# A change to a kernel

A Trainium2 kernel in raw Bass for eight cores. Each change is traced through the code before it is run; then its result is given, and at the end why.

## The inputs

The reference program's inputs, by name, type and shape, before any split over the cores:

~~~text
x: float32 [32, 256, 256]
ctx_1024: float32 [32, 256, 256]
itok_BxS2_4_31999: int32 [32, 256]
ctxb_2048x64: float32 [32, 256, 64]
L0_xattn_A: float32 [64, 64]
L0_xattn_Bmat: float32 [256, 64]
L0_xattn_Cmat: float32 [64, 256]
L0_xattn_W_in: float32 [256, 256]
L0_xattn_b_in: float32 [256]
L0_xattn_W_qkv: float32 [768, 256]
L0_xattn_b_qkv: float32 [768]
L0_xattn_W_o: float32 [256, 256]
L0_xattn_b_o: float32 [256]
L0_xattn_W_prog: float32 [256, 64]
L0_xattn_b_prog: float32 [256]
L0_xattn_g1: float32 [256]
L0_xattn_beta1: float32 [256]
L0_xattn_g2: float32 [256]
L0_xattn_beta2: float32 [256]
~~~

## The kernel

This version passes the check below. Parts that the changes do not touch are left out, as marked.

~~~python
from contextlib import ExitStack
import concourse.bass as bass
from concourse import mybir
F32 = mybir.dt.float32
F32R = mybir.dt.float32r
ALU = mybir.AluOpType
ACT = mybir.ActivationFunctionType
AX = mybir.AxisListType
P = 128
EPS = 1e-5
CORES = 8
def xattn_seq_kernel(nc, x, ctx_in, probs, wkvT, wqT, vectors, pack, rows, wprog, out):
    B, T, H = x.shape
    PR = probs.shape[2]
    S = PR
    HD = 32
    NH = H // HD
    NG = H // P
    NJ = P // HD
    NC = T // P
    SCALE = float(HD) ** -0.5
    TO = P // B
    NK = T // TO
    HV = HD + 1
    NS = 3
    assert TO == 32 and 2 * S == P and pack.shape[1] == 2 * NG * H + NG * S + H + S
    stack = ExitStack()
    with stack:
        def sb(name, shape, dt=F32):
            return stack.enter_context(nc.sbuf_tensor(name, shape, dt))
        def sem(name):
            return stack.enter_context(nc.semaphore(name))
        def sems(name, n):
            return [sem(f"{name}{i}") for i in range(n)]
        ident = sb("ident", [P, P])
# ... lines 36 to 38 left out
        sel_batch = sb("sel_batch", [P, B])
# ... lines 40 to 47 left out
        prob_part = sb("prob_part", [P, PR])
        prob_meanT = sb("prob_meanT", [PR, B, TO])
        wu_raw = sb("wu_raw", [P, NG, S])
        wu = sb("wu", [P, NG, S])
        bu = sb("bu", [P, 1])
        mod = sb("mod", [P, H])
        woT = packed[:, 0:NG * H].rearrange("p (k c) -> p k c", k=NG)
        win_nat = packed[:, NG * H:2 * NG * H].rearrange("p (m h) -> p m h", m=NG)
        bmat = packed[:, 2 * NG * H:2 * NG * H + NG * S].rearrange("p (m s) -> p m s", m=NG)
        c2 = packed[:, 2 * NG * H + NG * S:2 * NG * H + NG * S + H]
        aT2 = packed[:, 2 * NG * H + NG * S + H:]
        g1, beta1, bq, bk, bv, g2, beta2, b_in = [vecs[:, i] for i in range(8)]
# ... lines 60 to 69 left out
        neg_max = sb("neg_max", [P, NG, NC, P])
        neg_maxT = [sb(f"neg_maxT{i}", [P, NG, T], F32R) for i in range(2)]
# ... lines 72 to 79 left out
        oT_first = sb("oT_first", [P, NG, P])
# ... lines 81 to 87 left out
        out_sb = sb("out_sb", [P, 2, H])
        yu = sb("yu", [P, NK, B, TO])
        unit = [stack.enter_context(nc.psum_tensor(f"unit{i}", [P, 4, T], F32)) for i in range(NS)]
        bank = [stack.enter_context(nc.psum_tensor(f"bank{i}", [P, 2, T], F32)) for i in range(2)]
        flat0 = bank[0][:].rearrange("p a b -> p (a b)")
        values_v = flat0[:, 0:NH * HV].rearrange("p (h d) -> p h d", d=HV)
        u_bank = bank[1][S:P, 1, 0:P]
        turn_bank = bank[1][:, 0, :].rearrange("p (g t) -> p g t", g=NG)
        y_bank = [bank[1][:, 1, :]] + [unit[2][:, 2, :]] * (NK - 1)
        z_bank = unit[0][0:S, 0, 0:B]
        out_bank = [unit[1][:, 2 * i, :] for i in range(2)]
        late_mod = unit[2][:, 3, :]
        late_bu = unit[2][S:P, 2, 0:1]
        clock_bank = unit[2][P - HD:P, 0:2].rearrange("p a b -> p (a b)")
        consts_pool = sem("consts_pool")
        consts_dve = sem("consts_dve")
        ones_done = sem("ones_done")
        v_ones = sem("v_ones")
        c_loaded = sems("c_loaded", B)
# ... lines 107 to 114 left out
        pack_in = sem("pack_in")
# ... lines 116 to 132 left out
        turned_psum = sem("turned_psum")
        setup_psum = sem("setup_psum")
        probs_summed = sem("probs_summed")
        sel_zero = sem("sel_zero")
        cT_done = sem("cT_done")
        xT_done = sem("xT_done")
        k_done = sem("k_done")
        q_done = sem("q_done")
        v_done = sem("v_done")
        turned_done = sem("turned_done")
        setup_done = sem("setup_done")
        score_psum = sems("score_psum", 2)
        max_done = sem("max_done")
        logit_psum = sems("logit_psum", 2)
        exp_done = sem("exp_done")
        first_psum = sem("first_psum")
        first_max_done = sem("first_max_done")
        first_bias_done = sem("first_bias_done")
# ... lines 151 to 156 left out
        oT_psum = sem("oT_psum")
        oT_done = sem("oT_done")
# ... lines 159 to 173 left out
        u_psum = sem("u_psum")
        u_done = sem("u_done")
# ... lines 176 to 178 left out
        z_ready = sem("z_ready")
        y_ready = sem("y_ready")
        def wait(eng, s, value):
            if value > 0:
                eng.wait_ge(s, value)
        pairs = [("scores", 0, 0), ("scores", 0, 1), ("logits", 0, 0), ("scores", 1, 0), ("logits", 0, 1), ("scores", 1, 1),
                 ("logits", 1, 0), ("scores", 2, 0), ("logits", 1, 1), ("scores", 2, 1), ("logits", 2, 0), ("logits", 2, 1),
                 ("scores", 3, 0), ("scores", 3, 1), ("logits", 3, 0), ("logits", 3, 1)]
        def unit_number(what, s, g, u):
            return 2 * pairs.index((what, s, g)) + u
        def unit_of(what, s, g, u):
            return unit[unit_number(what, s, g, u) % NS]
        singles = [("context", 0), ("keys", 0), ("x", 0), ("queries", 0), ("context", 1), ("values", 0), ("keys", 1), ("x", 1),
                   ("turned", 0), ("queries", 1), ("context", 2), ("values", 1), ("turned", 1), ("x", 2), ("keys", 2),
                   ("context", 3), ("queries", 2), ("turned", 2), ("values", 2), ("x", 3), ("keys", 3), ("turned", 3),
                   ("queries", 3), ("first", 3), ("turned", 4), ("values", 3), ("turned", 5),
                   ("first values", 0), ("firstT", 3), ("turned", 6), ("setup", 0), ("turned", 7)]
        def bank_number(what, n):
            i = singles.index((what, n))
            if i < singles.index(("queries", 3)):
                return i % 2
            return 1 if what in ("first", "firstT", "setup") or (what, n) == ("turned", 5) else 0
        def bank_of(what, n):
            return bank[bank_number(what, n)]
        def bank_before(what, n):
            i = singles.index((what, n))
            same = [one for one in singles[:i] if bank_number(*one) == bank_number(what, n)]
            return same[-1] if same else None
        def single_read(what, n):
            return {"context": (cT_done, n + 1), "x": (xT_done, n + 1), "keys": (k_done, n + 1), "queries": (q_done, n + 1),
                    "values": (v_done, n + 1), "turned": (turned_done, n + 1), "setup": (setup_done, n + 1),
                    "first": (first_exp, 1), "firstT": (firstT_done, 1),
                    "first values": (o_done, 1)}[what]
        last_parts = [(slice(0, H // 2), out_bank[(NK - 1) % 2][:, 0:H // 2]), (slice(H // 2, H), turn_bank[:, 0])]
        block = stack.enter_context(nc.Block())
        @block.sync
        def _(sp):
            def load_c(b):
                sp.dma_start(c_in[:, b], ctx_in[b].rearrange("(c p) h -> p c h", p=P)).then_inc(c_loaded[b], 16)
            def load_x(b):
                sp.dma_start(x_in[:, b], x[b].rearrange("(c p) h -> p c h", p=P)).then_inc(x_loaded[b], 16)
            sp.dma_start(c_in[:, 0, 0], ctx_in[0, 0:P]).then_inc(c_first[0], 16)
            load_x(0)
            sp.dma_start(wkv[:, :, 0:H], wkvT[:, :, 0:H]).then_inc(wk_in, 16)
            sp.dma_start(wq[:], wqT).then_inc(wq_in, 16)
            load_c(1)
            sp.dma_start(wkv[:, :, H:2 * H], wkvT[:, :, H:2 * H]).then_inc(wv_in, 16)
            load_x(1)
            for b in range(2, B):
                load_c(b)
                load_x(b)
            sp.dma_start(packed[:], pack).then_inc(pack_in, 16)
            sp.dma_start(prob_in[:], probs.rearrange("b (k t) s -> (b k) t s", k=TO)).then_inc(progs_in, 16)
            sp.dma_start(wprogT[:], wprog).then_inc(progs_in, 16)
            sp.dma_start(row_in[:], rows.unsqueeze(0).broadcast_to([P, 2, H])).then_inc(rows_in, 16)
            for b in range(B):
                sp.dma_start(resid[TO * b:TO * b + TO], x[b].rearrange("(k t) h -> t k h", t=TO)).then_inc(resid_in, 16)
            for k in range(NK):
                sp.wait_ge(out_done, k + 1 + (k == NK - 1))
                sp.dma_start(out[:, TO * k:TO * k + TO], out_sb[:, k % 2]).then_inc(stored[k % 2], 16)
            for n in range(2):
                sp.wait_ge(stored[n], 16 * (NK // 2))
        @block.gpsimd
        def _(pool):
            pool.memset(ident[:], 0.0).then_inc(consts_pool, 1)
            pool.wait_ge(consts_pool, 1)
            pool.affine_select(out=ident[:], in_=ident[:], compare_op=ALU.not_equal, fill=1.0, base=0,
                               pattern=[[-1, P]], channel_multiplier=1).then_inc(consts_pool, 1)
            pool.memset(neg_max[:], 0.0).then_inc(consts_pool, 1)
            pool.wait_ge(consts_dve, 1)
            def deviations(b, first, moments, done):
                pool.wait_ge(moments, 1)
                pool.tensor_tensor(rstd1[:, b, first:first + 2], rstd1[:, b, first:first + 2], minus_half[:], ALU.pow)\
                    .then_inc(done, 1)
            def normalise(src, b, first, rstd, done):
                pool.wait_ge(rstd, 1)
                for c in range(NC):
                    m = first + c
                    last = pool.tensor_scalar(src[:, b, c], src[:, b, c], mv1[:, b, m, 0:1], rstd1[:, b, m:m + 1],
                                              ALU.subtract, ALU.mult)
                last.then_inc(done, 1)
            for b in range(B):
                deviations(b, 2, c_moments[b], c_rstd[b])
                if b == 0:
                    deviations(b, 0, x_moments[b], x_rstd[b])
                if b:
                    if b > 1:
                        normalise(c_in, b, 2, c_rstd[b], c_normed[b])
                    deviations(b, 0, x_moments[b], x_rstd[b])
                    normalise(x_in, b, 0, x_rstd[b], x_normed[b])
            pool.wait_ge(progs_in, 16 * 2)
            pool.tensor_tensor(prob_in[:, 0:4], prob_in[:, 0:4], prob_in[:, 4:8], ALU.add).then_inc(probs_summed, 1)
            pool.wait_ge(probs_summed, 1)
            pool.tensor_tensor(prob_in[:, 0:2], prob_in[:, 0:2], prob_in[:, 2:4], ALU.add).then_inc(probs_summed, 1)
            pool.wait_ge(probs_summed, 2)
            pool.tensor_tensor(prob_part[:], prob_in[:, 0], prob_in[:, 1], ALU.add).then_inc(probs_summed, 1)
            pool.wait_ge(rows_in, 16)
            pool.wait_ge(resid_in, 16 * B)
            pool.tensor_tensor(resid[:], resid[:], row_in[:, 0].unsqueeze(1).broadcast_to([P, NK, H]), ALU.add)\
                .then_inc(resid_pre, 1)
            for k in range(NK):
                pool.wait_ge(stats2_done, k + 1)
                pool.tensor_tensor(rstd2[:], rstd2[:], minus_half[:, 0:1], ALU.pow).then_inc(pool_pow2, 1)
                pool.wait_ge(norm2_done, k + 1)
                if k == 0:
                    pool.wait_ge(setup_done, 3)
                pool.tensor_tensor(resid[:, k], resid[:, k], mod[:], ALU.add).then_inc(base_done, 1)
        @block.scalar
        def _(act):
            act.dma_start(c_in[:, 0, 1], ctx_in[0, P:T]).then_inc(c_first[1], 16)
            act.dma_start(vecs[:], vectors).then_inc(vecs_in, 16)
            act.wait_ge(consts_dve, 2)
            act.activation(table_seed[:, 0:1], table_seed[:, 1:2], ACT.Exp)
            def context(b):
                act.wait_ge(vecs_in, 16)
                act.wait_ge(cT_psum, b + 1)
                for k in range(NG if b else 1):
                    last = act.activation(cnT[b % 2][:, k], bank_of("context", b)[:, k], ACT.Identity,
                                          scale=g1[:, k:k + 1], bias=beta1[:, k:k + 1])
                last.then_inc(cT_done, 1)
            def states(b):
                act.wait_ge(xT_psum, b + 1)
                for k in range(NG if b else 1):
                    last = act.activation(xnT[b % 2][:, k], bank_of("x", b)[:, k], ACT.Identity,
                                          scale=g1[:, k:k + 1], bias=beta1[:, k:k + 1])
                last.then_inc(xT_done, 1)
            def keys(b):
                act.wait_ge(k_psum, b + 1)
                for g in range(NG):
                    last = act.activation(kT[b][:, g], bank_of("keys", b)[:, g], ACT.Identity, bias=bk[:, g:g + 1])
                last.then_inc(k_done, 1)
            def queries(b):
                act.wait_ge(q_psum, b + 1)
                for g in range(NG):
                    last = act.activation(qT[b][:, g], bank_of("queries", b)[:, g], ACT.Identity, bias=bq[:, g:g + 1])
                last.then_inc(q_done, 1)
            def keep_values(b):
                act.wait_ge(v_psum, b + 1)
                act.wait_ge(v_ones, 1)
                for c in range(NC):
                    last = act.activation(v_aug[:, b, c, :, 0:HD],
                                          bank_of("values", b)[:, c].rearrange("p (h d) -> p h d", d=HD), ACT.Identity)
                last.then_inc(v_done, 1)
            def exponentials(s, g, u):
                act.wait_ge(logit_psum[u], 2 * (2 * s + g) + 2)
                act.activation(probs_exp[s][:, NJ * g + 2 * u:NJ * g + 2 * u + 2].rearrange("p j c t -> p (j c) t"),
                               unit_of("logits", s, g, u)[:], ACT.Exp, scale=SCALE).then_inc(exp_done, 1)
            def keep_maxima(s, g):
                act.wait_ge(turned_psum, 2 * s + g + 1)
                act.activation(neg_maxT[s % 2][:, g], bank_of("turned", 2 * s + g)[:, 0], ACT.Identity).then_inc(turned_done, 1)
            def turn_first():
                act.wait_ge(oT_psum, 1)
                for g in range(NG):
                    last = act.activation(oT_first[:, g], turn_bank[:, g], ACT.Identity, bias=bv[:, g:g + 1])
                last.then_inc(oT_done, 1)
            def first_exponentials():
                act.wait_ge(first_bias_done, 1)
                for g in range(NG):
                    last = act.activation(first_rows[:, g], bank_of("first", B - 1)[:, g], ACT.Exp,
                                          scale=SCALE, bias=first_bias[:, g:g + 1])
                last.then_inc(first_exp, 1)
            def keep_first():
                act.wait_ge(firstT_psum, 1)
                act.activation(first_probs[:].rearrange("p g c t -> p (g c) t"),
                               bank_of("firstT", B - 1)[:].rearrange("p a (c t) -> p (a c) t", t=P), ACT.Identity)\
                    .then_inc(firstT_done, 1)
            context(0)
# ... lines 346 to 368 left out
            exponentials(1, 1, 0)
            exponentials(1, 1, 1)
            first_exponentials()
            keep_values(3)
            exponentials(2, 0, 0)
            exponentials(2, 0, 1)
            keep_first()
            exponentials(2, 1, 0)
            exponentials(2, 1, 1)
            turn_first()
            keep_maxima(3, 0)
            for g in range(NG):
                for u in range(2):
                    exponentials(3, g, u)
            for t in range(1, T):
                act.wait_ge(z_ready, t)
                act.activation(yu[0:S, t // TO, :, t % TO], z_bank, ACT.Silu).then_inc(y_ready, 1)
        @block.vector
        def _(dve):
            dve.memset(minus_half[:], -0.5).then_inc(consts_dve, 1)
            dve.memset(table_seed[:], 0.0).then_inc(consts_dve, 1)
            dve.memset(ones[:], 1.0).then_inc(consts_dve, 1)
            dve.memset(sel_batch[:], 0.0).then_inc(sel_zero, 1)
            dve.wait_ge(sel_zero, 1)
            for b in range(B):
                dve.memset(sel_batch[TO * b:TO * b + TO, b:b + 1], 1.0 / T).then_inc(sel_zero, 1)
            dve.memset(v_aug[:, :, :, :, HD:HV], 1.0).then_inc(v_ones, 1)
            dve.memset(yu[0:S, 0, :, 0:1], 0.0).then_inc(y_ready, 1)
            dve.wait_ge(consts_dve, 3)
            dve.tensor_copy(ones_r[:], ones[:]).then_inc(ones_done, 1)
            def statistics(src, b, first, loaded, stat, moments):
                for c in range(NC):
                    dve.wait_ge(loaded[c % len(loaded)], 16)
                    ins = dve.bn_stats(stat1[:, b, first + c], src[:, b, c])
                ins.then_inc(stat, 1)
                dve.wait_ge(stat, 1)
                for c in range(NC):
                    ins = dve.bn_aggr(mv1[:, b, first + c], stat1[:, b, first + c])
                ins.then_inc(stat, 1)
                dve.wait_ge(stat, 2)
                dve.tensor_scalar(rstd1[:, b, first:first + 2], mv1[:, b, first:first + 2, 1], EPS, None, ALU.add)\
                    .then_inc(moments, 1)
            def context_statistics(b):
                statistics(c_in, b, 2, [c_loaded[b]] if b else c_first, c_stat[b], c_moments[b])
            def state_statistics(b):
                statistics(x_in, b, 0, [x_loaded[b]], x_stat[b], x_moments[b])
            def maximum(s, g, u):
                dve.wait_ge(score_psum[u], 2 * (2 * s + g) + 2)
                dve.wait_ge(consts_pool, 3)
                dve.tensor_reduce(neg_max[:, g, :, 2 * HD * u:2 * HD * u + 2 * HD:HD].rearrange("p c j -> p j c"),
                                  unit_of("scores", s, g, u)[:].rearrange("p (j c) t -> p j c t", c=NC),
                                  AX.X, ALU.max, negate=True).then_inc(max_done, 1)
            def keep_maxima(s, g):
                dve.wait_ge(turned_psum, 2 * s + g + 1)
                dve.tensor_copy(neg_maxT[s % 2][:, g], bank_of("turned", 2 * s + g)[:, 0]).then_inc(turned_done, 1)
            def normalise(src, b, first, rstd, done):
                dve.wait_ge(rstd, 1)
                for c in range(NC):
                    m = first + c
                    dve.tensor_scalar(src[:, b, c], src[:, b, c], mv1[:, b, m, 0:1], rstd1[:, b, m:m + 1],
                                      ALU.subtract, ALU.mult).then_inc(done, 1)
            context_statistics(0)
            state_statistics(0)
# ... lines 432 to 444 left out
            for g in range(NG):
                last = dve.tensor_scalar(qT[0][:, g], bank_of("queries", 0)[:, g], bq[:, g:g + 1], None, ALU.add)
            last.then_inc(q_done, 1)
            context_statistics(2)
            def divide_first():
                dve.wait_ge(o_psum, 2)
                dve.reciprocal(rinv[:], values_v[:, :, HD]).then_inc(dve_rinv, 1)
                dve.wait_ge(dve_rinv, 1)
                dve.tensor_tensor(o_sb[:], values_v[:, :, 0:HD], rinv[:].unsqueeze(2).broadcast_to([P, NH, HD]),
                                  ALU.mult).then_inc(o_done, 1)
            def divide(k):
                dve.wait_ge(later_psum, B * k)
                dve.reciprocal(rinv[:], values_v[:, :, HD]).then_inc(later_rinv, 1)
                dve.wait_ge(later_rinv, k)
                dve.tensor_tensor(o_sb[:], values_v[:, :, 0:HD], rinv[:].unsqueeze(2).broadcast_to([P, NH, HD]),
                                  ALU.mult).then_inc(later_o_done, 1)
            def keep_turned(k):
                dve.wait_ge(laterT_psum, NJ * k)
                dve.tensor_tensor(oT[:], turn_bank, bv.unsqueeze(2).broadcast_to([P, NG, P]), ALU.add).then_inc(laterT_done, 1)
            def setup_input():
                dve.wait_ge(setup_psum, 1)
                nat = bank_of("setup", 0)[:, 0, 0:NG * S].rearrange("p (k s) -> p k s", k=NG)
                for k in range(NG):
                    dve.tensor_scalar(wu[:, k], nat[:, k], g2[:, k:k + 1], None, ALU.mult)
                dve.tensor_copy(wu_raw[:], nat)
                dve.tensor_copy(prob_meanT[:], bank_of("setup", 0)[0:PR, 1, 0:B].unsqueeze(2).broadcast_to([PR, B, TO]))\
                    .then_inc(setup_done, 1)
            def setup_shift():
                dve.wait_ge(setup_psum, 2)
                dve.tensor_copy(bu[S:P, :], late_bu).then_inc(setup_done, 1)
            def setup_rows():
                dve.wait_ge(rows_in, 16)
                dve.tensor_tensor(mod[:], late_mod, row_in[:, 1], ALU.add).then_inc(setup_done, 1)
            def first_maximum():
                dve.wait_ge(first_psum, NJ)
                dve.tensor_reduce(first_max[:], bank_of("first", B - 1)[:], AX.X, ALU.max, negate=True)\
                    .then_inc(first_max_done, 1)
                dve.wait_ge(first_max_done, 1)
                dve.tensor_scalar(first_bias[:], first_max[:], SCALE, None, ALU.mult).then_inc(first_bias_done, 1)
            maximum(0, 0, 0)
            maximum(0, 0, 1)
# ... lines 486 to 493 left out
            maximum(1, 0, 1)
            keep_maxima(1, 0)
            maximum(1, 1, 0)
            maximum(1, 1, 1)
            keep_maxima(1, 1)
            maximum(2, 0, 0)
            maximum(2, 0, 1)
            first_maximum()
            keep_maxima(2, 0)
            maximum(2, 1, 0)
            maximum(2, 1, 1)
            keep_maxima(2, 1)
            setup_input()
            maximum(3, 0, 0)
            divide_first()
            maximum(3, 0, 1)
            maximum(3, 1, 0)
            maximum(3, 1, 1)
            def make_rows(k):
                dve.wait_ge(y_psum, B * (k + 1))
                dve.wait_ge(resid_pre, 1)
                dve.tensor_tensor(resid[:, k], y_bank[k], resid[:, k], ALU.add).then_inc(x1_done, 1)
                dve.wait_ge(x1_done, k + 1)
                dve.bn_stats(stat2[:], resid[:, k]).then_inc(dve_stat2, 1)
                dve.wait_ge(dve_stat2, k + 1)
                dve.bn_aggr(mv2[:], stat2[:]).then_inc(dve_mv2, 1)
                dve.wait_ge(dve_mv2, k + 1)
                dve.tensor_scalar(nmean2[:], mv2[:, 0:1], -1.0, None, ALU.mult)
                dve.tensor_scalar(rstd2[:], mv2[:, 1:2], EPS, None, ALU.add).then_inc(stats2_done, 1)
                if k == 0:
                    keep_maxima(B - 1, 1)
                dve.wait_ge(pool_pow2, k + 1)
                dve.tensor_scalar(xn2[:], resid[:, k], nmean2[:], rstd2[:], ALU.add, ALU.mult).then_inc(norm2_done, 1)
            def make_input(k):
                if k == 0:
                    setup_shift()
                dve.wait_ge(x2T_psum, NJ * (k + 1))
                dve.tensor_copy(xn2T[:], turn_bank).then_inc(x2T_done, 1)
                dve.wait_ge(u_psum, 2 * (k + 1))
                dve.tensor_scalar(yu[S:P, k].rearrange("p b t -> p (b t)"), u_bank, bu[S:P, :], None, ALU.add)\
                    .then_inc(u_done, 1)
            def output(k):
                dve.wait_ge(out_psum, B * (k + 1))
                dve.wait_ge(base_done, k + 1)
                wait(dve, stored[k % 2], 16 * (k // 2))
                dve.tensor_tensor(out_sb[:, k % 2], out_bank[k % 2], resid[:, k], ALU.add).then_inc(out_done, 1)
            make_rows(0)
            make_input(0)
            setup_rows()
            divide(1)
            for k in range(1, NK):
# ... lines 545 to 555 left out
            for n, (cols, src) in enumerate(last_parts):
                dve.wait_ge(out_psum, B * (NK - 1) + n + 1)
                dve.tensor_tensor(out_sb[:, k % 2, cols], src, resid[:, k, cols], ALU.add).then_inc(out_done, 1)
        @block.tensor
        def _(pe):
            def raise_clock(n):
                for _ in range(n):
                    pe.matmul(bank[0][:, 0, 0:P], ident[:], ident[:], start=True, stop=True)
            def take_bank(what, n):
                if bank_before(what, n):
                    pe.wait_ge(*single_read(*bank_before(what, n)))
                return bank_of(what, n)
            def take_units(what, s, g):
                for u in range(2):
                    i = unit_number(what, s, g, u)
                    if i >= NS:
                        before, s1, g1_ = pairs[(i - NS) // 2]
                        pe.wait_ge(max_done if before == "scores" else exp_done, 4 * s1 + 2 * g1_ + (i - NS) % 2 + 1)
            def transposes(src, b, halves, normed, by_block):
                for c in range(NC):
                    pe.wait_ge(normed, c + 1 if by_block else 1)
                    for k in range(NG):
                        last = pe.transpose(halves[k][:, P * c:P * c + P], src[:, b, c, P * k:P * k + P], ident[:])
                return last
            def context_transposed(b):
                dst = take_bank("context", b)
                halves = [dst[:, 0], unit[0][:, 0] if b == 0 else dst[:, 1]]
                transposes(c_in, b, halves, c_normed[b], b < 2).then_inc(cT_psum, 1)
            def x_transposed(b):
                dst = take_bank("x", b)
                halves = [dst[:, 0], unit[1][:, 0] if b == 0 else dst[:, 1]]
                transposes(x_in, b, halves, x_normed[b], b < 1).then_inc(xT_psum, 1)
            def keys(b):
                pe.wait_ge(wk_in, 16)
                pe.wait_ge(cT_done, b + 1)
                if b == 0:
                    pe.wait_ge(c_second_half, 1)
                dst = take_bank("keys", b)
                for g in range(NG):
                    for k in range(NG):
                        last = pe.matmul(dst[:, g], wkv[:, k, P * g:P * g + P], cnT[b % 2][:, k],
                                         start=(k == 0), stop=(k == NG - 1))
                last.then_inc(k_psum, 1)
            def queries(b):
                pe.wait_ge(wq_in, 16)
                pe.wait_ge(xT_done, b + 1)
                if b == 0:
                    pe.wait_ge(x_second_half, 1)
                dst = take_bank("queries", b)
                for g in range(NG):
                    for k in range(NG):
                        last = pe.matmul(dst[:, g], wq[:, k, P * g:P * g + P], xnT[b % 2][:, k],
                                         start=(k == 0), stop=(k == NG - 1))
                last.then_inc(q_psum, 1)
            def project_values(b):
                pe.wait_ge(wv_in, 16)
                dst = take_bank("values", b)
                for c in range(NC):
                    for k in range(NG):
                        last = pe.matmul(dst[:, c], cnT[b % 2][:, k, P * c:P * c + P], wkv[:, k, H:2 * H],
                                         start=(k == 0), stop=(k == NG - 1))
                last.then_inc(v_psum, 1)
            def head_rows(j):
                return slice(HD * j, HD * j + HD)
            def scores(s, g):
                pe.wait_ge(k_done, s + 1)
                pe.wait_ge(q_done, s + 1)
                take_units("scores", s, g)
                for c in range(NC):
                    for j in range(NJ):
                        prod = pe.matmul(unit_of("scores", s, g, j // 2)[:, 2 * (j % 2) + c],
                                         qT[s][head_rows(j), g, P * c:P * c + P], kT[s][head_rows(j), g],
                                         start=True, stop=True, tile_position=(HD * j, 0))
                        if c == NC - 1:
                            prod.then_inc(score_psum[j // 2], 1)
            def maxima(s, g):
                pe.wait_ge(max_done, 4 * s + 2 * g + 2)
                dst = take_bank("turned", 2 * s + g)
                for c in range(NC):
                    last = pe.transpose(dst[:, 0, P * c:P * c + P], neg_max[:, g, c], ident[:])
                last.then_inc(turned_psum, 1)
            def logits(s, g):
                pe.wait_ge(turned_done, 2 * s + g + 1)
                pe.wait_ge(ones_done, 1)
                take_units("logits", s, g)
                for c in range(NC):
                    for j in range(NJ):
                        pe.matmul(unit_of("logits", s, g, j // 2)[:, 2 * (j % 2) + c],
                                  kT[s][head_rows(j), g, P * c:P * c + P], qT[s][head_rows(j), g],
                                  start=True, stop=False, tile_position=(HD * j, 0))
                    for j in range(NJ):
                        prod = pe.matmul(unit_of("logits", s, g, j // 2)[:, 2 * (j % 2) + c],
                                         ones_r[head_rows(j)], neg_maxT[s % 2][head_rows(j), g],
                                         start=False, stop=True, tile_position=(HD * j, 0))
                        if c == NC - 1:
                            prod.then_inc(logit_psum[j // 2], 1)
            def setup_input():
                dst = take_bank("setup", 0)
                pe.wait_ge(pack_in, 16)
                for k in range(NG):
                    for m in range(NG):
                        pe.matmul(dst[:, 0, S * k:S * k + S], win_nat[:, m, P * k:P * k + P], bmat[:, m],
                                  start=(m == 0), stop=(m == NG - 1))
                pe.wait_ge(probs_summed, 3)
                pe.wait_ge(sel_zero, 1 + B)
                pe.matmul(dst[0:PR, 1, 0:B], prob_part[:], sel_batch[:], start=True, stop=True).then_inc(setup_psum, 1)
            def setup_last():
                pe.wait_ge(setup_done, 1)
                pe.wait_ge(exp_done, 4 * (B - 1) + 2)
                for k in range(NG):
                    pe.matmul(late_bu, wu_raw[:, k], beta2[:, k:k + 1], start=(k == 0), stop=False)
                for m in range(NG):
                    pe.matmul(late_bu, bmat[:, m], b_in[:, m:m + 1], start=False, stop=(m == NG - 1))
                pe.matmul(late_mod, prob_meanT[:].rearrange("p b t -> p (b t)"), wprogT[:], start=True, stop=True)\
                    .then_inc(setup_psum, 1)
            def first_scores():
                e = B - 1
                pe.wait_ge(k_done, e + 1)
                pe.wait_ge(q_done, e + 1)
                dst = take_bank("first", e)
                for g in range(NG):
                    for j in range(NJ):
                        prod = pe.matmul(dst[head_rows(j), g], qT[e][head_rows(j), g, 0:TO], kT[e][head_rows(j), g],
                                         start=True, stop=True, tile_position=(HD * j, HD * j))
                        if g == NG - 1:
                            prod.then_inc(first_psum, 1)
            def first_transposed():
                pe.wait_ge(first_exp, 1)
                dst = take_bank("firstT", B - 1)
                for g in range(NG):
                    for c in range(NC):
                        last = pe.transpose(dst[:, g, P * c:P * c + P], first_rows[:, g, P * c:P * c + P], ident[:])
                last.then_inc(firstT_psum, 1)
            def values_first(first):
                for h in range(NH):
                    g, j = divmod(h, NJ)
                    for c in range(NC):
                        for b in (first, first + 1):
                            if b == B - 1:
                                weights = first_probs[:, g, c, TO * j:TO * j + TO]
                            else:
                                weights = probs_exp[b][:, h, c, 0:TO]
                            last = pe.matmul(values_v[TO * b:TO * b + TO, h], weights, v_aug[:, b, c, h],
                                             start=(c == 0), stop=(c == NC - 1), tile_position=(0, TO * b))
                last.then_inc(o_psum, 1)
            def values(k, b, h, c):
                prod = pe.matmul(values_v[TO * b:TO * b + TO, h], probs_exp[b][:, h, c, TO * k:TO * k + TO],
                                 v_aug[:, b, c, h], start=(c == 0), stop=(c == NC - 1), tile_position=(0, TO * b))
                if h == NH - 1 and c == NC - 1:
                    prod.then_inc(later_psum, 1)
            def two_batches(k, first, heads):
                for h in heads:
                    for c in range(NC):
                        for b in (first, first + 1):
                            values(k, b, h, c)
            def half_head(k, n):
                if n == 0:
                    pe.wait_ge(later_o_done, k - 1)
                for b in range(B):
                    values(k, b, n // NC, n % NC)
            def out_transposed():
                pe.wait_ge(o_done, 1)
                for g in range(NG):
                    last = pe.transpose(turn_bank[:, g], o_sb[:].rearrange("p h d -> p (h d)")[:, P * g:P * g + P],
                                        ident[:])
                last.then_inc(oT_psum, 1)
            def first_project(part):
                cols, g = slice(H // 2 * (part // 2), H // 2 * (part // 2) + H // 2), part % 2
                if part == 0:
                    pe.wait_ge(oT_done, 1)
                prod = pe.matmul(y_bank[0][:, cols], oT_first[:, g], woT[:, g, cols], start=(g == 0), stop=(g == NG - 1))
                if part == 3:
                    prod.then_inc(y_psum, B)
            def first_norm_transposed():
                pe.wait_ge(norm2_done, 1)
                for g in range(NG):
                    last = pe.transpose(turn_bank[:, g], xn2[:, P * g:P * g + P], ident[:])
                last.then_inc(x2T_psum, NJ)
            def scan_input(k, g):
                if g == 0:
                    pe.wait_ge(x2T_done, k + 1)
                for i in range(2):
                    prod = pe.matmul(u_bank[HD * i:HD * i + HD], wu[:, g, HD * i:HD * i + HD], xn2T[:, g],
                                     start=(g == 0), stop=(g == NG - 1), tile_position=(0, S + HD * i))
                    if g == NG - 1:
                        prod.then_inc(u_psum, 1)
            def keep_clock_tiled(columns):
                pe.matmul(clock_bank[:, 0:columns], aT2[:, 0:HD], woT[:, 0, 0:columns], start=True, stop=True,
                          tile_position=(0, P - HD))
            def turned(src, g, done):
                for i in range(NJ):
                    at = P * g + HD * i
                    prod = pe.matmul(turn_bank[HD * i:HD * i + HD, g], src[:, at:at + HD], ident[:],
                                     start=True, stop=True, tile_position=(0, HD * i))
                    if g == NG - 1:
                        prod.then_inc(done, 1)
            def o_turned(k, g):
                if g == 0:
                    pe.wait_ge(later_o_done, k)
                    pe.wait_ge(u_done, k)
                turned(o_sb[:].rearrange("p h d -> p (h d)"), g, laterT_psum)
            def norm_turned(k, g):
                if g == 0:
                    pe.wait_ge(norm2_done, k + 1)
                turned(xn2[:], g, x2T_psum)
            def project(k, part):
                n, g = divmod(part, 2)
                if part == 0:
                    pe.wait_ge(laterT_done, k)
                cols = slice(H // 2 * n, H // 2 * n + H // 2)
                for b in range(B):
                    prod = pe.matmul(y_bank[k][TO * b:TO * b + TO, cols], oT[:, g, TO * b:TO * b + TO], woT[:, g, cols],
                                     start=(g == 0), stop=(g == NG - 1), tile_position=(0, TO * b))
                    if part == 3:
                        prod.then_inc(y_psum, 1)
            def output(k, n):
                if n == 0:
                    wait(pe, out_done, k - 1)
                cols = slice(H // 2 * n, H // 2 * n + H // 2)
                for b in range(B):
                    prod = pe.matmul(out_bank[k % 2][TO * b:TO * b + TO, cols], yu[:, k, b], c2[:, cols],
                                     start=True, stop=True, tile_position=(0, TO * b))
                    if n == 1:
                        prod.then_inc(out_psum, 1)
# ... lines 780 to 808 left out
            keys(3)
            maxima(1, 1)
            scores(2, 0)
            queries(3)
            logits(1, 1)
            first_scores()
            maxima(2, 0)
            scores(2, 1)
            project_values(3)
            logits(2, 0)
            maxima(2, 1)
            take_bank("first values", 0)
            pe.wait_ge(exp_done, 8)
            pe.wait_ge(v_done, B)
            values_first(0)
            first_transposed()
            logits(2, 1)
            setup_input()
            scores(3, 0)
            pe.wait_ge(exp_done, 12)
            pe.wait_ge(firstT_done, 1)
            values_first(2)
            scores(3, 1)
            pe.wait_ge(setup_done, 1)
            out_transposed()
            maxima(3, 0)
            for part in range(4):
                first_project(part)
            logits(3, 0)
            maxima(3, 1)
            logits(3, 1)
            setup_last()
            first_norm_transposed()
            two_batches(1, 0, range(0, 3))
            scan_input(0, 0)
            scan_input(0, 1)
            two_batches(1, 0, range(3, 8))
            pe.wait_ge(exp_done, 4 * B)
            def values_beside(k, parts):
                for n in parts:
                    half_head(k, n)
                keep_clock_tiled(192 if len(parts) < 2 else 160)
            def beside_step_first(at):
                parts = {10: 0, 13: 1, 18: 2, 19: 3, 20: 4, 21: 5, 22: 6, 23: 7, 24: 8, 25: 9, 28: 10, 31: 11}
                if 1 <= at < 9:
                    two_batches(1, 2, [at - 1])
                    keep_clock_tiled(160)
                elif at in (11, 12):
# ... lines 857 to 918 left out
            for t in range(1, T):
                k, at = t // TO + 1, t % TO
                pe.wait_ge(y_ready, t)
                if (t - 1) % TO == 0:
                    pe.wait_ge(u_done, (t - 1) // TO + 1)
                for i in range(2):
                    z = pe.matmul(z_bank[HD * i:HD * i + HD], aT2[:, HD * i:HD * i + HD],
# ... lines 926 to 938 left out
_BATCHED = ["x", "ctx_1024", "ctxb_2048x64"]
def kernel(**inputs):
# ... lines 941 to 946 left out
    H = w["W_o"].shape[0]
    def halves(a):
        return a.reshape(2, 128, a.shape[1]).transpose(1, 0, 2)
    def column(v):
        return v.reshape(2, 128).T
# ... lines 952 to 967 left out
        for core in range(CORES):
# ... lines 969 to 971 left out
        for core in range(CORES):
            maps[core][f"in_{name}"] = a
    for name in _BATCHED + list(shared):
        one = maps[0][f"in_{name}"]
        args.append(nc.dram_tensor(f"in_{name}", one.shape, mb.dt.from_np(one.dtype), kind="ExternalInput").ap())
    out = nc.dram_tensor("out_0", (share,) + given["x"].shape[1:], mb.dt.float32, kind="ExternalOutput").ap()
# ... lines 978 to 981 left out
~~~

## The check

Each version is built for the chip and then run in the instruction-level simulator with its race detector on. The run must end, and the outputs must be finite and agree with the reference within bounds. A version can fail by a data race, a semaphore race, a deadlock, NaN or inf, wrong values, a read of memory that it has not written, or a refusal by the build. The simulator fills memory that was never written with NaN and refuses most reads of bytes that still belong to an earlier tile.

## Change 1, to the kernel above

~~~diff
--- before.py
+++ after.py
@@ -97,6 +97,7 @@
         z_bank = unit[0][0:S, 0, 0:B]
         out_bank = [unit[1][:, 2 * i, :] for i in range(2)]
         late_mod = unit[2][:, 3, :]
+        late_mean = unit[2][0:PR, 1, 0:B]
         late_bu = unit[2][S:P, 2, 0:1]
         clock_bank = unit[2][P - HD:P, 0:2].rearrange("p a b -> p (a b)")
         consts_pool = sem("consts_pool")
@@ -141,6 +142,7 @@
         v_done = sem("v_done")
         turned_done = sem("turned_done")
         setup_done = sem("setup_done")
+        wu_done = sem("wu_done")
         score_psum = sems("score_psum", 2)
         max_done = sem("max_done")
         logit_psum = sems("logit_psum", 2)
@@ -182,8 +184,8 @@
             if value > 0:
                 eng.wait_ge(s, value)
         pairs = [("scores", 0, 0), ("scores", 0, 1), ("logits", 0, 0), ("scores", 1, 0), ("logits", 0, 1), ("scores", 1, 1),
-                 ("logits", 1, 0), ("scores", 2, 0), ("logits", 1, 1), ("scores", 2, 1), ("logits", 2, 0), ("logits", 2, 1),
-                 ("scores", 3, 0), ("scores", 3, 1), ("logits", 3, 0), ("logits", 3, 1)]
+                 ("logits", 1, 0), ("scores", 2, 0), ("logits", 1, 1), ("scores", 2, 1), ("logits", 2, 0), ("scores", 3, 0),
+                 ("logits", 2, 1), ("scores", 3, 1), ("logits", 3, 0), ("logits", 3, 1)]
         def unit_number(what, s, g, u):
             return 2 * pairs.index((what, s, g)) + u
         def unit_of(what, s, g, u):
@@ -192,14 +194,16 @@
                    ("turned", 0), ("queries", 1), ("context", 2), ("values", 1), ("turned", 1), ("x", 2), ("keys", 2),
                    ("context", 3), ("queries", 2), ("turned", 2), ("values", 2), ("x", 3), ("keys", 3), ("turned", 3),
                    ("queries", 3), ("first", 3), ("turned", 4), ("values", 3), ("turned", 5),
-                   ("first values", 0), ("firstT", 3), ("turned", 6), ("setup", 0), ("turned", 7)]
+                   ("first values", 0), ("firstT", 3), ("turned", 6), ("setup", 0)]
         def bank_number(what, n):
             i = singles.index((what, n))
             if i < singles.index(("queries", 3)):
                 return i % 2
-            return 1 if what in ("first", "firstT", "setup") or (what, n) == ("turned", 5) else 0
+            return 1 if what in ("first", "firstT") or (what, n) in (("turned", 5), ("turned", 6)) else 0
         def bank_of(what, n):
             return bank[bank_number(what, n)]
+        def turned_place(n):
+            return unit_of("logits", B - 1, 1, 0)[:, 0] if n == 2 * B - 1 else bank_of("turned", n)[:, 0]
         def bank_before(what, n):
             i = singles.index((what, n))
             same = [one for one in singles[:i] if bank_number(*one) == bank_number(what, n)]
@@ -281,7 +285,7 @@
                 pool.tensor_tensor(rstd2[:], rstd2[:], minus_half[:, 0:1], ALU.pow).then_inc(pool_pow2, 1)
                 pool.wait_ge(norm2_done, k + 1)
                 if k == 0:
-                    pool.wait_ge(setup_done, 3)
+                    pool.wait_ge(setup_done, 4)
                 pool.tensor_tensor(resid[:, k], resid[:, k], mod[:], ALU.add).then_inc(base_done, 1)
         @block.scalar
         def _(act):
@@ -325,12 +329,7 @@
                                unit_of("logits", s, g, u)[:], ACT.Exp, scale=SCALE).then_inc(exp_done, 1)
             def keep_maxima(s, g):
                 act.wait_ge(turned_psum, 2 * s + g + 1)
-                act.activation(neg_maxT[s % 2][:, g], bank_of("turned", 2 * s + g)[:, 0], ACT.Identity).then_inc(turned_done, 1)
-            def turn_first():
-                act.wait_ge(oT_psum, 1)
-                for g in range(NG):
-                    last = act.activation(oT_first[:, g], turn_bank[:, g], ACT.Identity, bias=bv[:, g:g + 1])
-                last.then_inc(oT_done, 1)
+                act.activation(neg_maxT[s % 2][:, g], turned_place(2 * s + g), ACT.Identity).then_inc(turned_done, 1)
             def first_exponentials():
                 act.wait_ge(first_bias_done, 1)
                 for g in range(NG):
@@ -372,10 +371,9 @@
             keep_values(3)
             exponentials(2, 0, 0)
             exponentials(2, 0, 1)
-            keep_first()
             exponentials(2, 1, 0)
             exponentials(2, 1, 1)
-            turn_first()
+            keep_first()
             keep_maxima(3, 0)
             for g in range(NG):
                 for u in range(2):
@@ -420,7 +418,7 @@
                                   AX.X, ALU.max, negate=True).then_inc(max_done, 1)
             def keep_maxima(s, g):
                 dve.wait_ge(turned_psum, 2 * s + g + 1)
-                dve.tensor_copy(neg_maxT[s % 2][:, g], bank_of("turned", 2 * s + g)[:, 0]).then_inc(turned_done, 1)
+                dve.tensor_copy(neg_maxT[s % 2][:, g], turned_place(2 * s + g)).then_inc(turned_done, 1)
             def normalise(src, b, first, rstd, done):
                 dve.wait_ge(rstd, 1)
                 for c in range(NC):
@@ -452,6 +450,9 @@
                 dve.wait_ge(dve_rinv, 1)
                 dve.tensor_tensor(o_sb[:], values_v[:, :, 0:HD], rinv[:].unsqueeze(2).broadcast_to([P, NH, HD]),
                                   ALU.mult).then_inc(o_done, 1)
+            def turn_first():
+                dve.wait_ge(oT_psum, 1)
+                dve.tensor_tensor(oT_first[:], turn_bank, bv.unsqueeze(2).broadcast_to([P, NG, P]), ALU.add).then_inc(oT_done, 1)
             def divide(k):
                 dve.wait_ge(later_psum, B * k)
                 dve.reciprocal(rinv[:], values_v[:, :, HD]).then_inc(later_rinv, 1)
@@ -464,15 +465,17 @@
             def setup_input():
                 dve.wait_ge(setup_psum, 1)
                 nat = bank_of("setup", 0)[:, 0, 0:NG * S].rearrange("p (k s) -> p k s", k=NG)
-                for k in range(NG):
-                    dve.tensor_scalar(wu[:, k], nat[:, k], g2[:, k:k + 1], None, ALU.mult)
-                dve.tensor_copy(wu_raw[:], nat)
-                dve.tensor_copy(prob_meanT[:], bank_of("setup", 0)[0:PR, 1, 0:B].unsqueeze(2).broadcast_to([PR, B, TO]))\
+                dve.tensor_copy(wu_raw[:], nat).then_inc(setup_done, 1)
+                dve.tensor_tensor(wu[:], nat, g2.unsqueeze(2).broadcast_to([P, NG, S]), ALU.mult).then_inc(wu_done, 1)
+            def setup_mean():
+                dve.wait_ge(setup_psum, 2)
+                dve.tensor_copy(prob_meanT[:], late_mean.unsqueeze(2).broadcast_to([PR, B, TO]))\
                     .then_inc(setup_done, 1)
             def setup_shift():
-                dve.wait_ge(setup_psum, 2)
+                dve.wait_ge(setup_psum, 3)
                 dve.tensor_copy(bu[S:P, :], late_bu).then_inc(setup_done, 1)
             def setup_rows():
+                dve.wait_ge(setup_psum, 4)
                 dve.wait_ge(rows_in, 16)
                 dve.tensor_tensor(mod[:], late_mod, row_in[:, 1], ALU.add).then_inc(setup_done, 1)
             def first_maximum():
@@ -503,12 +506,13 @@
             maximum(2, 1, 0)
             maximum(2, 1, 1)
             keep_maxima(2, 1)
-            setup_input()
             maximum(3, 0, 0)
-            divide_first()
             maximum(3, 0, 1)
             maximum(3, 1, 0)
+            divide_first()
             maximum(3, 1, 1)
+            turn_first()
+            keep_maxima(3, 1)
             def make_rows(k):
                 dve.wait_ge(y_psum, B * (k + 1))
                 dve.wait_ge(resid_pre, 1)
@@ -520,15 +524,17 @@
                 dve.wait_ge(dve_mv2, k + 1)
                 dve.tensor_scalar(nmean2[:], mv2[:, 0:1], -1.0, None, ALU.mult)
                 dve.tensor_scalar(rstd2[:], mv2[:, 1:2], EPS, None, ALU.add).then_inc(stats2_done, 1)
-                if k == 0:
-                    keep_maxima(B - 1, 1)
                 dve.wait_ge(pool_pow2, k + 1)
                 dve.tensor_scalar(xn2[:], resid[:, k], nmean2[:], rstd2[:], ALU.add, ALU.mult).then_inc(norm2_done, 1)
             def make_input(k):
                 if k == 0:
-                    setup_shift()
+                    setup_input()
                 dve.wait_ge(x2T_psum, NJ * (k + 1))
                 dve.tensor_copy(xn2T[:], turn_bank).then_inc(x2T_done, 1)
+                if k == 0:
+                    setup_mean()
+                    setup_shift()
+                    dve.wait_ge(setup_done, 3)
                 dve.wait_ge(u_psum, 2 * (k + 1))
                 dve.tensor_scalar(yu[S:P, k].rearrange("p b t -> p (b t)"), u_bank, bu[S:P, :], None, ALU.add)\
                     .then_inc(u_done, 1)
@@ -630,9 +636,11 @@
                             prod.then_inc(score_psum[j // 2], 1)
             def maxima(s, g):
                 pe.wait_ge(max_done, 4 * s + 2 * g + 2)
-                dst = take_bank("turned", 2 * s + g)
+                if (s, g) != (B - 1, 1):
+                    take_bank("turned", 2 * s + g)
+                dst = turned_place(2 * s + g)
                 for c in range(NC):
-                    last = pe.transpose(dst[:, 0, P * c:P * c + P], neg_max[:, g, c], ident[:])
+                    last = pe.transpose(dst[:, P * c:P * c + P], neg_max[:, g, c], ident[:])
                 last.then_inc(turned_psum, 1)
             def logits(s, g):
                 pe.wait_ge(turned_done, 2 * s + g + 1)
@@ -651,21 +659,24 @@
                             prod.then_inc(logit_psum[j // 2], 1)
             def setup_input():
                 dst = take_bank("setup", 0)
-                pe.wait_ge(pack_in, 16)
                 for k in range(NG):
                     for m in range(NG):
-                        pe.matmul(dst[:, 0, S * k:S * k + S], win_nat[:, m, P * k:P * k + P], bmat[:, m],
-                                  start=(m == 0), stop=(m == NG - 1))
+                        last = pe.matmul(dst[:, 0, S * k:S * k + S], win_nat[:, m, P * k:P * k + P], bmat[:, m],
+                                         start=(m == 0), stop=(m == NG - 1))
+                last.then_inc(setup_psum, 1)
                 pe.wait_ge(probs_summed, 3)
                 pe.wait_ge(sel_zero, 1 + B)
-                pe.matmul(dst[0:PR, 1, 0:B], prob_part[:], sel_batch[:], start=True, stop=True).then_inc(setup_psum, 1)
-            def setup_last():
+                pe.wait_ge(exp_done, 4 * (B - 1) + 2)
+                pe.matmul(late_mean, prob_part[:], sel_batch[:], start=True, stop=True).then_inc(setup_psum, 1)
+            def setup_shift():
                 pe.wait_ge(setup_done, 1)
-                pe.wait_ge(exp_done, 4 * (B - 1) + 2)
                 for k in range(NG):
                     pe.matmul(late_bu, wu_raw[:, k], beta2[:, k:k + 1], start=(k == 0), stop=False)
                 for m in range(NG):
-                    pe.matmul(late_bu, bmat[:, m], b_in[:, m:m + 1], start=False, stop=(m == NG - 1))
+                    last = pe.matmul(late_bu, bmat[:, m], b_in[:, m:m + 1], start=False, stop=(m == NG - 1))
+                last.then_inc(setup_psum, 1)
+            def setup_rows():
+                pe.wait_ge(setup_done, 3)
                 pe.matmul(late_mod, prob_meanT[:].rearrange("p b t -> p (b t)"), wprogT[:], start=True, stop=True)\
                     .then_inc(setup_psum, 1)
             def first_scores():
@@ -733,6 +744,7 @@
                 last.then_inc(x2T_psum, NJ)
             def scan_input(k, g):
                 if g == 0:
+                    pe.wait_ge(wu_done, 1)
                     pe.wait_ge(x2T_done, k + 1)
                 for i in range(2):
                     prod = pe.matmul(u_bank[HD * i:HD * i + HD], wu[:, g, HD * i:HD * i + HD], xn2T[:, g],
@@ -817,32 +829,34 @@
             project_values(3)
             logits(2, 0)
             maxima(2, 1)
+            scores(3, 0)
             take_bank("first values", 0)
             pe.wait_ge(exp_done, 8)
             pe.wait_ge(v_done, B)
             values_first(0)
+            logits(2, 1)
             first_transposed()
-            logits(2, 1)
-            setup_input()
-            scores(3, 0)
+            scores(3, 1)
+            maxima(3, 0)
             pe.wait_ge(exp_done, 12)
             pe.wait_ge(firstT_done, 1)
             values_first(2)
-            scores(3, 1)
-            pe.wait_ge(setup_done, 1)
+            logits(3, 0)
             out_transposed()
-            maxima(3, 0)
+            maxima(3, 1)
+            pe.wait_ge(pack_in, 16)
             for part in range(4):
                 first_project(part)
-            logits(3, 0)
-            maxima(3, 1)
             logits(3, 1)
-            setup_last()
+            setup_input()
             first_norm_transposed()
-            two_batches(1, 0, range(0, 3))
+            setup_shift()
             scan_input(0, 0)
             scan_input(0, 1)
-            two_batches(1, 0, range(3, 8))
+            pe.wait_ge(setup_done, 2)
+            two_batches(1, 0, range(0, 2))
+            setup_rows()
+            two_batches(1, 0, range(2, 8))
             pe.wait_ge(exp_done, 4 * B)
             def values_beside(k, parts):
                 for n in parts:
~~~

### Trace

1. Hunks in order.
- `late_mean = unit[2][0:PR, 1, 0:B]` is a new PSUM view; `wu_done` is a new semaphore.
- `pairs` swaps `("logits",2,1)` and `("scores",3,0)`.
- `singles` loses `("turned",7)`; "setup" moves to bank 0 and turned 6 to bank 1; `turned_place(7)` is in a unit.
- Pool waits `setup_done` 4 instead of 3.
- `turn_first` moves from ScalarE to VectorE; `keep_first` moves after the batch 2 exponentials.
- VectorE setup splits into input, mean, shift and rows; `divide_first`, `keep_maxima(3,1)` and setup input move.
- PE `maxima`, setup parts, `scan_input`, the `pack_in` wait and the issue order change.

2. Unit rotation. With the new indices, number mod 3 gives: logits(2,0) 20,21 in units 2,0; scores(3,0) 22,23 in 1,2; logits(2,1) 24,25 in 0,1; scores(3,1) 26,27 in 2,0; logits(3,0) 28,29 in 1,2; logits(3,1) 30,31 in 0,1. The PE issues them in this same order. `take_units` then waits as follows.
- scores(3,0): max_done 12, exp_done 9.
- logits(2,1): exp_done 10, max_done 13.
- scores(3,1): max_done 14, exp_done 11.
- logits(3,0): exp_done 12, max_done 15.
- logits(3,1): max_done 16, exp_done 13.
Each wait names the reader of the number three lower, so no unit is overwritten early.

3. Do these waits cycle? VectorE runs maximum(3,0,0), (3,0,1), (3,1,0), `divide_first`, (3,1,1), `turn_first`, `keep_maxima(3,1)`. `divide_first` needs `o_psum` 2, from values_first(2). That needs exp_done 12 and firstT_done 1. The PE reaches it through maxima(3,0), which needs max_done 14 and, by `take_bank("turned", 6)`, firstT_done 1.
ScalarE runs exponentials(2,1,0) and (2,1,1), fed by logits(2,1), and then `keep_first`, fed by `first_transposed`. Both PE producers precede scores(3,1). Then `keep_maxima(3,0)` feeds logits(3,0), whose max_done 15 comes before `divide_first`. `out_transposed` needs o_done 1, and maxima(3,1) needs max_done 16, issued after `divide_first`. No cycle in this stretch.
Earlier, scores(3,0) now stands before values_first(0). Its exp_done 9 needs ScalarE to pass `first_exponentials` and `keep_values(3)`; `first_maximum` and project_values(3) have their PE inputs already issued. That closes too.

4. Banks of singles. After queries 3 (bank 0): first in 1, turned 4 and values 3 in 0, turned 5 in 1, first values in 0, firstT and turned 6 in 1, setup in 0. Waits: turned 5 on first_exp, firstT on turned_done 6, turned 6 on firstT_done, setup on o_done 1.
`out_transposed` writes `turn_bank` in bank 1 without `take_bank`, and its old `setup_done` wait is gone. Is turned 6 still being read? logits(3,0), issued just before, waits turned_done 7, which ends that read. Closed.

5. `turned_place(7)` is unit 0, columns `[:, 0]`, in the first 2 KiB bank of the unit. `maxima(3,1)` skips `take_bank` but waits max_done 16. The occupant was scores(3,1) u=1, whose maximum is the sixteenth. The older logits(2,1) u=0 there was read by exp_done 11. VectorE copies into `neg_maxT[1][:, 1]`; logits(3,1) waits turned_done 8 before its start=True matmul overwrites unit 0. Meanwhile ScalarE reads units 1 and 2 only, so no bank is shared.
Could turned_done 7 be met by VectorE's eighth copy instead of ScalarE's seventh? The eighth needs turned_psum 8, issued after logits(3,0) has waited for 7; the sixth was waited for by logits(2,1) before maxima(3,0). The counts are ordered.

6. `neg_max` reuse: maximum(3,0,*) waits for scores(3,0), issued after maxima(2,0); maximum(3,1,*) waits for scores(3,1), after maxima(2,1). The Trainium skill's TensorE page says matmuls start and complete in program order, so the old reads are over.

7. VectorE `turn_first`: PSUM `turn_bank` plus SBUF `bv` broadcast, the same legal operand shapes as `keep_turned`, with only one PSUM tensor input. It waits oT_psum 1, and `first_project` waits oT_done 1 before writing `y_bank[0]`, which shares bank 1. `bv` and `g2` come from `vecs`; the explicit VectorE `vecs_in` wait is not printed. It can be closed transitively: ScalarE `context` waits `vecs_in`, cT_done feeds the PE keys, and VectorE waits on products of those keys long before.

8. `pack_in`: the wait left `setup_input` and now precedes `first_project`, the first printed reader of `woT`; setup_input, setup_shift and later `aT2`/`c2` reads follow. Closed.

9. Setup counts. PE increments `setup_psum`: input 1, mean 2, shift 3, rows 4. VectorE waits 1, 2, 3, 4 in that order. VectorE increments `setup_done`: wu_raw 1, mean 2, bu 3, mod 4. PE waits 1 before reading `wu_raw`, 2 before the batches, 3 before `late_mod`; Pool waits 4 before reading `mod`. `wu` has `wu_done`, waited in `scan_input`. VectorE waits setup_done 3 before using `bu` as a pointer scalar, covering the stale-scalar hazard that the skill's VectorE page warns of.

10. Is `late_mean` free? unit 2 last held logits(3,0) u=1, read by exponentials(3,0,1), which raises exp_done to 14; the PE waits `4 * (B - 1) + 2` = 14. `prob_part` is covered by probs_summed 3, `sel_batch` by sel_zero 5. `wprogT` is covered through Pool's progs_in 32 before probs_summed. `late_mean` is in the first bank of unit 2, `late_bu` and `late_mod` in the second, so VectorE's mean read does not meet the shift matmuls. `late_mod` waits for setup_done 3, hence for the `late_bu` read in its bank.

11. Bank 0 after setup: VectorE reads `nat` twice, for `wu_raw` and `wu`. two_batches(1,0) overwrites this bank. `setup_done` 2 alone lies after both in VectorE order, and `scan_input` has already waited wu_done 1 and so covers the second read. Closed. The `clock_bank` matmuls come after `setup_rows`, hence after the mean read.

12. Does the setup sequence deadlock? PE: setup_input, first_norm_transposed (norm2_done 1), setup_shift (setup_done 1), scan_input, setup_done 2, two heads, setup_rows (setup_done 3), then the rest. VectorE: make_rows(0) gives norm2_done; setup_input gives setup_done 1; then x2T_psum 4, mean, shift, u_psum 2, rows. Each PE producer is issued before the VectorE wait that needs it. make_rows(0) needs Pool's pow, and Pool's setup_done 4 wait stands after that pow. `divide(1)` follows setup_rows, whose setup_psum 4 needs only setup_done 3. No cycle.

13. Scan bank: `u_bank` is bank 1, partitions 64 to 127. y_bank[0] there was read before norm2_done, and `turn_bank` before x2T_done, which `scan_input` waits for. Later, y_bank[1] in unit 2's second bank is written by project(1) after laterT_done 1, which follows VectorE's `late_mod` read.

14. The left-out lines of `beside_step`, `beside_step_first` and the k loop are unchanged and not judged.

15. The riskiest access is maxima(3,1) into unit 0 without `take_bank`. It is closed by `pe.wait_ge(max_done, 4 * s + 2 * g + 2)` before it and turned_done 8 after it. The traced waits leave no unordered access, shared count or cycle, so the forecast is a pass.

Verdict before the run: it passes the check (chance of passing: 88 in 100).

### Result

The version passed the check. It also gave the right result on a Trainium2 chip.

## Why change 1 passed

A near version failed with a data race:

~~~text
RaceCondition: Single-core race (core 0)
READ(bu) without proper synchronization with prior op WRITE(bu) which is DVE instruction #100, but this READ is only synchronized with DVE instructions through #98.
Prior Instruction I-985 : DVE TensorCopy wait:S[setup_psum]>=3 out=[dt.float32@bu_set+64:[[1, 64], [1, 1]]] in=[dt.float32@unit2_set+66048:[[1024, 64], [1, 1]]]  update:S[setup_done]++1
[cut]
~~~

From that version to this one:

~~~diff
--- before.py
+++ after.py
@@ -535,4 +535,5 @@
                     setup_mean()
                     setup_shift()
+                    dve.wait_ge(setup_done, 3)
                 dve.wait_ge(u_psum, 2 * (k + 1))
                 dve.tensor_scalar(yu[S:P, k].rearrange("p b t -> p (b t)"), u_bank, bu[S:P, :], None, ALU.add)\
~~~

The easiest place to break was `bu`. `setup_shift()` writes it with `dve.tensor_copy(bu[S:P, :], late_bu)`, and the next VectorE compute instruction reads `bu[S:P, :]` as a pointer scalar.

In the kernel before the change, that write stood ahead of `dve.tensor_copy(xn2T[:], turn_bank)`. The PE's wait on `x2T_done` inside `scan_input`, before its matmuls, therefore put the write before `u_psum`. The change moves the write after the `xn2T` copy, so `u_psum` 2 now proves VectorE progress only up to that copy.

The added `dve.wait_ge(setup_done, 3)` restores the order. The counts are `wu_raw` 1, `prob_meanT` 2, `bu` 3, so 3 can be met only once `bu` has landed.

The near version lacks exactly this line. Its message names the `bu` write as DVE instruction #100 and says the read is synchronized only through #98. Number 98 is likely the `xn2T` copy, with the mean copy as 99.

The deciding rule agrees with the message, and the Trainium skill's VectorE page warns of the same hazard: a read-after-write between two VectorE instructions needs a wait or an explicit drain, and a `[P,1]` scalar read by the next op can be stale. The near version was not run on the chip.

The trace in hindsight. The forecast was right. Step 9 decided it: "VectorE waits setup_done 3 before using `bu` as a pointer scalar", the very line whose absence raced in the near version.

Step 15 ranked `maxima(3,1)` into unit 0 as riskiest. Its waits, `max_done` 16 and `turned_done` 8, recount correctly, and the pass agrees.

The result also agrees with step 12 on the setup cycle and with step 11 on the bank 0 reuse. Step 14 left unseen lines unjudged, and step 13's later reuse of unit 2 partly depends on calls in those lines.

To carry over. When a write of a per-partition scalar is moved later on VectorE, check whether the cross-engine semaphore that used to cover it is still incremented after it. If not, the reader needs another order after the write, such as its own wait on the writer's count.
